# A change to a kernel

A Trainium2 kernel in raw Bass. Each change is traced through the code before it is run; then its result is given, and at the end why.

## The inputs

From the reference program:

~~~python
kernel_name = 'mk_gnn_preln_d2_gnn_r32_1fde11'
~~~

The reference program's inputs, by name, type and shape:

~~~text
x: float32 [50000, 128]
src: int32 [25000]
dst: int32 [25000]
edge_type_4: int32 [25000]
node_type_3: int32 [50000]
L0_gnn_Wk: float32 [3, 128, 128]
L0_gnn_bk: float32 [3, 128]
L0_gnn_Wq: float32 [3, 128, 128]
L0_gnn_bq: float32 [3, 128]
L0_gnn_Wv: float32 [3, 128, 128]
L0_gnn_bv: float32 [3, 128]
L0_gnn_Wa: float32 [3, 128, 128]
L0_gnn_ba: float32 [3, 128]
L0_gnn_rel_pri: float32 [4, 8]
L0_gnn_rel_att: float32 [4, 8, 16, 16]
L0_gnn_rel_msg: float32 [4, 8, 16, 16]
L0_gnn_skip: float32 [3]
L0_gnn_ln_g: float32 [3, 128]
L0_gnn_ln_b: float32 [3, 128]
L1_gnn_W1: float32 [128, 128]
L1_gnn_b1: float32 [128]
L1_gnn_W2: float32 [128, 128]
L1_gnn_b2: float32 [128]
~~~

## The kernel

This version passes the check below. Parts that the changes do not touch are left out, as marked.

~~~python
from contextlib import ExitStack
import concourse.bass as bass
from concourse import mybir
F32 = mybir.dt.float32
BF16 = mybir.dt.bfloat16
FP16 = mybir.dt.float16
I32 = mybir.dt.int32
ALU = mybir.AluOpType
ACT = mybir.ActivationFunctionType
AX = mybir.AxisListType
P = 128
D = 128
N = 50000
E = 25000
TYPES = 3
RELS = 4
HEADS = 8
DK = D // HEADS
ET = -(-E // P)
EP = ET * P
HALF = ET // 2
U = 4
EG = ET // U
NT = -(-N // P)
NP = NT * P
# ... lines 26 to 35 stand in the diff
NW = 131
C_RA, C_NA, C_SO, C_SI, C_IDX, C_RSTD, C_NMR, C_TYPE = 128, 129, 130, 131, 132, 133, 134, 135
NJ = 4
NGR = -(-NT // NJ)
SKIP = 100000
RESET = -1.0e38
NB = 14
NC = ET // NB
BH = NB * HEADS
BC = NC * P
HW = 2 * (NB - 1) * HEADS + HEADS
EPS = 1e-5
SPLIT = 3
K9 = TYPES * SPLIT
CW = 129
# ... lines 51 to 56 stand in the diff
                       rel_msg, skip, ln_g, ln_b, W1, b1, W2, b2, out):
    top = ExitStack()
    with top, nc.allow_non_contiguous_dma(reason="small parameter and index lists"):
        def dram(name, shape, dt):
            return nc.dram_tensor(name, shape, dt, kind="Internal").ap()
        xt = dram("xt", [NP, RW], F32)
        xd_rows = dram("xd_rows", [EP, NW], F32)
# ... lines 64 to 70 stand in the diff
        keep_row = dram("keep_row", [EP], BF16)
        dst_pad = dram("dst_pad", [EP + P], I32)
        src_pad = dram("src_pad", [EP + P], I32)
        et_pad = dram("et_pad", [EP + P], I32)
        type_pad = dram("type_pad", [NP], I32)
        def sb_in(ctx):
            return lambda name, shape, dt: ctx.enter_context(nc.sbuf_tensor(name, shape, dt))
        def ps_in(ctx):
            return lambda name, shape, dt: ctx.enter_context(nc.psum_tensor(name, shape, dt))
        def sem_in(ctx):
            return lambda name: ctx.enter_context(nc.semaphore(name))
        def phase_sems(prefix=""):
            held = []
            def take(name):
                held.append(nc.alloc_semaphore(prefix + name))
                return held[-1]
            def clear():
                nc.all_engine_barrier()
                nc.clear_and_free_semaphores(held)
                nc.all_engine_barrier()
            return take, clear
        sb, sem = sb_in(top), sem_in(top)
# ... lines 93 to 96 left out
        kk9 = sb("kk9", [P, K9], F32)
        typ9 = sb("typ9", [K9, 1], F32)
        a3 = sb("a3", [P, TYPES], F32)
# ... lines 100 to 120 left out
        def aggregate(st, tmp, mean, var, link):
            nc.vector.tensor_tensor(tmp[:, 0], st[:, :, 1], st[:, :, 4], ALU.add)
            nc.vector.tensor_tensor(tmp[:, 1], st[:, :, 1], st[:, :, 4], ALU.subtract)
            link(nc.vector.tensor_tensor(tmp[:, 2], st[:, :, 2], st[:, :, 5], ALU.add))
            nc.vector.tensor_scalar(mean, tmp[:, 0], 0.5, None, ALU.mult)
            nc.vector.tensor_scalar(tmp[:, 2], tmp[:, 2], 1.0 / D, EPS, ALU.mult, ALU.add)
            link(nc.vector.scalar_tensor_tensor(tmp[:, 1], tmp[:, 1], 0.25, tmp[:, 1], ALU.mult, ALU.mult))
            return nc.vector.tensor_tensor(var, tmp[:, 1], tmp[:, 2], ALU.add)
        turn = {}
        def settle(eng, name):
            if name not in turn:
                turn[name] = sem(f"turn_{name}")
            eng.sem_inc(turn[name], 1)
        def sort_edges():
            with ExitStack() as ctx:
                lb = sb_in(ctx)
                ls, clear = phase_sems("sort_")
# ... lines 138 to 151 left out
                with nc.Block() as block:
                    @block.sync
                    def _(sp):
                        sp.dma_start(all_i[:], dst_pad[1:1 + P].partition_broadcast(P)).then_inc(row_in, 16)
                        with sp.Fori(1, ET) as t:
                            sp.wait_ge(row_set, t)
                            settle(sp, "sp")
                            sp.dma_start(all_i[:], dst_pad[bass.ds(t * P + 1, P)].partition_broadcast(P)).then_inc(row_in, 16)
                    @block.scalar
                    def _(act):
                        for k, pad in enumerate((dst_pad, src_pad, et_pad)):
                            act.dma_start(col_i[:, k], pad[1:1 + EP].rearrange("(t p) -> p t", p=P)).then_inc(cols_in, 16)
                    @block.tensor
                    def _(pe):
                        pe.wait_ge(cols_in, 48)
                        pe.nop()
                    @block.gpsimd
                    def _(pool):
                        pool.memset(earlier[:], 1.0).then_inc(tri, 1)
                        pool.wait_ge(tri, 1)
                        pool.affine_select(out=earlier[:], in_=earlier[:], compare_op=ALU.is_ge, fill=0.0, base=-1,
                                           pattern=[[-1, P]], channel_multiplier=1).then_inc(tri, 1)
                        with pool.Fori(0, ET) as t:
                            pool.wait_ge(ready, t + 1)
                            settle(pool, "pool")
                            for k, pad in enumerate((dst_pad, src_pad, et_pad)):
                                pool.indirect_dma_start(out=pad.rearrange("(n o) -> n o", o=1),
                                                        out_offset=bass.IndirectOffsetOnAxis(ap=place[:], axis=0),
                                                        in_=moved[:, k:k + 1], in_offset=None).then_inc(sent, 16)
                        pool.wait_ge(sent, 48 * ET)
                    @block.vector
                    def _(dve):
                        with dve.Fori(0, ET) as t:
                            dve.wait_ge(row_in, t * 16 + 16)
                            dve.tensor_scalar(all_f[:, bass.ds(t * P, P)], all_i[:], 0.5, None, ALU.add).then_inc(row_set, 1)
# ... lines 187 to 190 left out
                        def tile(t, first):
                            n = [0]
                            def link(ins):
                                n[0] += 1
                                ins.then_inc(step_v, 1)
                                dve.wait_ge(step_v, t * K + n[0])
# ... lines 197 to 205 left out
                            dve.sem_inc(ready, 1)
# ... lines 207 to 212 left out
        with ExitStack() as ctx:
            lb, lp = sb_in(ctx), ps_in(ctx)
            ls, clear = phase_sems("list_")
# ... lines 216 to 227 left out
            with nc.Block() as block:
                @block.sync
                def _(sp):
                    for pad, given in ((dst_pad, dst), (src_pad, src), (et_pad, edge_type)):
                        sp.dma_start(pad[1:1 + E].rearrange("(a b) -> a b", b=25),
                                     given.rearrange("(a b) -> a b", b=25)).then_inc(padded, 16)
                    sp.wait_ge(pads_set, 3)
                    for pad, k in ((dst_pad, 0), (src_pad, 0), (et_pad, 1)):
                        sp.dma_start(pad[0:1].rearrange("(o b) -> o b", o=1), pad_i[:, 1, 0:1]).then_inc(padded, 16)
                        sp.dma_start(pad[1 + E:EP + 3].rearrange("(o b) -> o b", o=1),
                                     pad_i[:, k, 0:EP + 2 - E]).then_inc(padded, 16)
                    sp.dma_start(type_pad[0:N].rearrange("(a b) -> a b", b=50),
                                 node_type.rearrange("(a b) -> a b", b=50)).then_inc(padded, 16)
                    sp.dma_start(type_pad[N:NP].rearrange("(o b) -> o b", o=1), pad_i[:, 1, 1:1 + NP - N]).then_inc(padded, 16)
                    sp.wait_ge(padded, 16 * 11)
                    for k in range(2):
                        sp.dma_start(pair_i[:, k], dst_pad[1 + k:1 + k + EP].rearrange("(p t) -> p t", p=P)).then_inc(pairs_in, 16)
                @block.gpsimd
                def _(pool):
                    pool.memset(pad_i[:, 0], N).then_inc(pads_set, 1)
                    pool.memset(pad_i[:, 1, 0:1], -1).then_inc(pads_set, 1)
                    pool.memset(pad_i[:, 1, 1:P], 0).then_inc(pads_set, 1)
                @block.vector
                def _(dve):
                    dve.memset(ones[:], 1.0).then_inc(falls_step, 1)
                    dve.wait_ge(pairs_in, 32)
                    dve.tensor_copy(pair_f[:], pair_i[:]).then_inc(falls_step, 1)
                    dve.wait_ge(falls_step, 2)
                    dve.tensor_tensor(falls[:], pair_f[:, 0], pair_f[:, 1], ALU.is_gt).then_inc(falls_step, 1)
                    dve.wait_ge(falls_step, 3)
                    dve.reduce_sum(falls_p[:], falls[:], AX.X).then_inc(falls_step, 1)
                    dve.wait_ge(summed, 1)
                    dve.tensor_copy(count[:], total[:]).then_inc(falls_step, 1)
                    dve.wait_ge(falls_step, 5)
                @block.tensor
                def _(pe):
                    pe.wait_ge(falls_step, 4)
                    nc.tensor.matmul(total[:], falls_p[:], ones[:], start=True, stop=True).then_inc(summed, 1)
# ... lines 266 to 269 left out
        with ExitStack() as ctx:
            lb, lp = sb_in(ctx), ps_in(ctx)
            ls, clear = phase_sems()
            rows = lb("rows", [HALF, 5, 2, P], I32)
# ... lines 274 to 278 left out
            ty_i = lb("ty_i", [P, LO], I32)
            ty_hot = lb("ty_hot", [P, TYPES, LO], BF16)
# ... lines 281 to 286 left out
            rowk = lb("rowk", [K9, 4], F32)
            rowk_i = lb("rowk_i", [K9, 1], I32)
            hot_hi = lb("hot_hi", [P, U, 2, P], BF16)
            hot_lo = lb("hot_lo", [P, U, 2, LO], BF16)
            deg = lb("deg", [P, 2, LO], F32)
            node_f = lb("node_f", [P, LO], F32)
            node_i = lb("node_i", [P, LO], I32)
            cum = lb("cum", [P, LO], F32)
            has = lb("has", [P, LO], F32)
            zero = lb("zero", [P, LO], F32)
            power = lb("power", [P, 2, LO], F32)
            at3 = lb("at3", [P, 3, LO], F32)
            upper = lb("upper", [P, P], F32)
            pri = lb("pri", [P, RELS], F32)
            bias_f = lb("bias_f", [SPLIT, TYPES * 3 * D], F32)
            bias_r = lb("bias_r", [SPLIT, TYPES * 3 * D], F32)
            bias_p = lb("bias_p", [SPLIT, SPLIT, TYPES * 3 * D], BF16)
            tab_f = lb("tab_f", [K9, CW + GW], F32)
            tab_r = lb("tab_r", [K9, CW + GW], F32)
            tab_p = lb("tab_p", [K9, SPLIT, CW + GW], BF16)
# ... lines 307 to 312 stand in the diff
            weights_in = ls("weights_in")
            rel_zero = ls("rel_zero")
            pool_c = ls("pool_c")
            vec = ls("vec")
# ... lines 317 to 322 left out
            tot_ready = ls("tot_ready")
            offs_ready = ls("offs_ready")
            powed = ls("powed")
            deg_ready = ls("deg_ready")
# ... lines 327 to 338 stand in the diff
                        sp.dma_start(rel_row[c * HALF:(c + 1) * HALF], rel_flag[:, :, c]).then_inc(stored, 16)
# ... lines 340 to 349 stand in the diff
                        act.dma_start(w_kv[:, t, 0], Wk[t]).then_inc(weights_in, 16)
                        act.dma_start(w_kv[:, t, 1], Wv[t]).then_inc(weights_in, 16)
                        act.dma_start(w_q[:, t], Wq[t]).then_inc(weights_in, 16)
                        act.dma_start(w_a[:, t], Wa[t]).then_inc(weights_in, 16)
# ... lines 354 to 357 left out
                    act.dma_start(a3[:], skip.partition_broadcast(P)).then_inc(sk_in, 16)
                    for t in range(TYPES):
                        r9 = slice(SPLIT * t, SPLIT * t + SPLIT)
                        act.dma_start(sk9[r9], skip[t:t + 1].partition_broadcast(SPLIT)).then_inc(sk_in, 16)
                        act.dma_start(tab_f[r9, 0:D], ba[t].partition_broadcast(SPLIT)).then_inc(weights_in, 16)
                        act.dma_start(tab_f[r9, CW:CW + D], ln_g[t].partition_broadcast(SPLIT)).then_inc(weights_in, 16)
                        act.dma_start(tab_f[r9, CW + D:CW + GW], ln_b[t].partition_broadcast(SPLIT)).then_inc(weights_in, 16)
                        at = 2 * D * t
                        act.dma_start(bias_f[:, at:at + D], bk[t].partition_broadcast(SPLIT)).then_inc(weights_in, 16)
                        act.dma_start(bias_f[:, at + D:at + 2 * D], bv[t].partition_broadcast(SPLIT)).then_inc(weights_in, 16)
                        at = 2 * D * TYPES + D * t
                        act.dma_start(bias_f[:, at:at + D], bq[t].partition_broadcast(SPLIT)).then_inc(weights_in, 16)
# ... lines 370 to 374 left out
                        act.dma_start(pri[hs, :], rel_pri[:, h].partition_broadcast(DK)).then_inc(weights_in, 16)
                    act.wait_ge(sk_in, 16 * 4)
                    nc.scalar.activation(a3[:], a3[:], ACT.Exp, scale=-1.0).then_inc(exps, 1)
# ... lines 378 to 383 stand in the diff
                    pool.memset(rel_v[:], 0.0).then_inc(rel_zero, 1)
                    pool.memset(ident[:], 0.0).then_inc(pool_c, 1)
                    pool.memset(identb[:], 0.0).then_inc(pool_c, 1)
# ... lines 387 to 391 left out
                    pool.affine_select(out=upper[:], in_=upper[:], compare_op=ALU.is_ge, fill=0.0, base=-1,
                                       pattern=[[1, P]], channel_multiplier=-1).then_inc(pool_c, 1)
                    pool.iota(iota_i[:], [[1, LO]], base=0, channel_multiplier=0).then_inc(pool_c, 1)
# ... lines 395 to 400 stand in the diff
                    def link(ins):
                        n[0] += 1
                        ins.then_inc(vec, 1)
                        dve.wait_ge(vec, n[0])
                    dve.memset(zero[:], 0.0).then_inc(vec, 1)
                    dve.memset(ones3[:], 1.0).then_inc(vec, 1)
                    n[0] = 2
                    dve.wait_ge(pool_c, 10)
                    dve.tensor_copy(iota_h[:], iota_i[:]).then_inc(vec, 1)
                    dve.tensor_copy(iota3[:], iota_i[:, 0:4]).then_inc(vec, 1)
                    dve.tensor_copy(kk9[:], kk_i[:]).then_inc(vec, 1)
# ... lines 412 to 417 stand in the diff
                    dve.wait_ge(rows_in, 16 * 5)
                    link(dve.tensor_copy(rowf[:], rows[:]))
                    link(dve.tensor_tensor(flag[:, 1], rowf[:, 0], rowf[:, 1], ALU.is_equal))
                    link(dve.tensor_copy(keep_flag[:], flag[:, 1]))
                    link(dve.tensor_tensor(flag[:, 2], rowf[:, 0], rowf[:, 2], ALU.is_equal))
                    for r in range(RELS):
                        link(dve.tensor_scalar(rel_flag[:, r], rowf[:, 4], float(r), None, ALU.is_equal))
# ... lines 425 to 427 left out
                    for c in range(2):
                        dve.tensor_copy(cols[:, :, c * HALF:(c + 1) * HALF], tp[c][:]).then_inc(vec, 1)
                    n[0] += 2
                    dve.wait_ge(vec, n[0])
                    for to, k in ((ends_i[:, :, 1], 0), (out_i[:], 1), (ends_i[:, :, 0], 2)):
                        dve.tensor_copy(to, cols[:, k]).then_inc(vec, 1)
                    n[0] += 3
                    dve.wait_ge(ty_in, 16)
                    for t in range(TYPES):
                        dve.tensor_scalar(ty_hot[:, t], ty_i[:], float(t), None, ALU.is_equal).then_inc(ty_ready, 1)
# ... lines 438 to 441 left out
                    def hot(g, first, last):
                        for u in range(U):
                            t = g * U + u
                            if not first:
                                dve.wait_ge(hists, t - U + 1)
                            for s in range(2):
                                dve.tensor_scalar(hot_hi[:, u, s], iota_h[:, 0:P], hilo[:, s, 0, bass.ds(t, 1)], None,
                                                  ALU.is_equal).then_inc(hots, 1)
                                dve.tensor_scalar(hot_lo[:, u, s], iota_h[:], hilo[:, s, 1, bass.ds(t, 1)], None,
                                                  ALU.is_equal).then_inc(hots, 1)
                    edge_groups(dve, hot)
                    dve.wait_ge(exps, 2)
                    link(dve.tensor_scalar_add(a3[:], a3[:], 1.0))
                    link(dve.reciprocal(a3[:], a3[:]))
                    link(dve.tensor_scalar_add(sk9[:], sk9[:], 1.0))
                    link(dve.reciprocal(sk9[:], sk9[:]))
                    dve.wait_ge(weights_in, 16 * (16 + 18 + 3 * HEADS))
                    link(dve.tensor_scalar(pri[:], pri[:], DK ** -0.5, None, ALU.mult))
                    for r in range(RELS):
# ... lines 461 to 466 stand in the diff
                        link(dve.tensor_copy(p[:, 0], f[:]))
                        link(dve.tensor_tensor(r[:], f[:], p[:, 0], ALU.subtract))
                        link(dve.tensor_copy(p[:, 1], r[:]))
# ... lines 470 to 472 left out
                        for k in range(SPLIT):
                            link(dve.tensor_scalar(rowk[0:rows_n, 2:3], rowk[0:rows_n, part:part + 1], float(k), None, ALU.is_equal))
# ... lines 475 to 481 left out
                    dve.tensor_scalar_min(has[:], hist[1][:], 1.0).then_inc(vec, 1)
                    n[0] += 1
                    link(dve.tensor_tensor_scan(cum[:], hist[1][:], zero[:], 0.0, ALU.add, ALU.add))
                    dve.sem_inc(tot_ready, 1)
# ... lines 486 to 489 left out
                    link(dve.tensor_tensor(at3[:, 2], cum[:], node_f[:], ALU.add))
                    dve.wait_ge(powed, 1)
                    link(dve.reciprocal(power[:], power[:]))
                    link(dve.tensor_tensor(at3[:, 0:2], power[:], power[:], ALU.mult))
                    link(dve.tensor_tensor(at3[:, 0:2], at3[:, 0:2], deg[:], ALU.mult))
# ... lines 495 to 500 stand in the diff
                    pe.wait_ge(flags_ready, 1)
                    for c in range(2):
                        for k, at in enumerate((0, 1, 3, 4)):
                            nc.tensor.transpose(tp[c][:, k], rowf[:, at, c], ident[0:HALF, 0:HALF]).then_inc(tps, 1)
                    def product(g, first, last):
                        for u in range(U):
                            t = g * U + u
                            pe.wait_ge(hots, 4 * t + 4)
                            for s in range(2):
                                m = nc.tensor.matmul(hist[s][:], hot_hi[:, u, s], hot_lo[:, u, s],
                                                     start=first and u == 0, stop=last and u == U - 1)
                            m.then_inc(hists, 1)
# ... lines 513 to 632 stand in the diff
        msg_all = ab("msg_all", [P, EP], F32)
        what = ab("what", [BH, BC], F32)
        att_all = what
        def place_of(s):
            return (s % NB) * NC + s // NB
        with ExitStack() as ctx:
            lb = lambda n, shape, dt: ctx.enter_context(nc.sbuf_tensor(f"att_{n}", shape, dt))
            lp = lambda n, shape, dt: ctx.enter_context(nc.psum_tensor(f"att_{n}", shape, dt))
            ls, clear = phase_sems("att_")
            RX, RM, RN, RO, RB = 6, 4, 6, 5, 6
            xsd = lb("xsd", [P, RX, 2, RW], F32)
            hh = lb("hh", [P, 2, 2, D], F32)
            hm = lb("hm", [P, 2, 2, TYPES, P], F32)
            typesT = lb("typesT", [K9, 4, 2, P], BF16)
            mask_in_t = lb("mask_in_t", [P, RM, 2, TYPES, P], BF16)
# ... lines 648 to 665 left out
            mh = lb("mh4", [P, 2, NJ], F32)
# ... lines 667 to 702 left out
            with nc.Block() as block:
                @block.gpsimd
                def _(pool):
                    pool.memset(headw[:], 1.0).then_inc(made, 1)
                    pool.memset(mh[:], -0.5).then_inc(made, 1)
# ... lines 708 to 713 left out
                    for s in range(STEPS):
                        if on(s):
# ... lines 716 to 721 left out
                            for k in range(2):
                                pool.indirect_dma_start(
                                    out=xsd[:, v, k, :], out_offset=None, in_=xt,
                                    in_offset=bass.IndirectOffsetOnAxis(ap=ends_i[:, n, k:k + 1], axis=0)).then_inc(got[v], 16)
                        k = s - 2
                        if on(k):
                            v = k % RX
                            pool.wait_ge(got[v], k // RX * 32 + 32)
                            pool.tensor_copy(ats[:, place_of(k)], xsd[:, v, :, C_SO:C_IDX + 1]).then_inc(ats_ready, 1)
# ... lines 731 to 741 left out
                        if s % 2 == 0 and 0 <= c < NGR + 3:
# ... lines 743 to 756 left out
                            pool.tensor_tensor(nrs[b][:], nve[:], mh[:], ALU.pow).then_inc(rs_done, 1)
                @block.sync
                def _(sp):
                    for t in range(TYPES):
                        at = 2 * D * TYPES + D * t
                        sp.dma_start(bias9[SPLIT * t:SPLIT * t + SPLIT, 0:2], bias3[:, 2 * D * t:2 * D * (t + 1)].rearrange("k (a d) -> k a d", a=2)).then_inc(bias_in, 16)
                        sp.dma_start(bias9[SPLIT * t:SPLIT * t + SPLIT, 2], bias3[:, at:at + D]).then_inc(bias_in, 16)
                    def node_load(g):
                        n0, j = g * NJ * P, jn(g)
                        if g >= RN:
                            sp.wait_ge(r2_done, g - RN + 1)
                        sp.dma_start(nxr[g % RN][:, 0:j], xt[n0:n0 + j * P].rearrange("(p j) w -> p j w", p=P)[:, :, 0:NW]).then_inc(nx_in[g % RN], 16)
                        if g >= RO:
                            sp.wait_ge(gb_ready, 2 * (g - RO) + 2)
                        sp.dma_start(noh[g % RO][:, 0:j * P], node_hot[:, n0:n0 + j * P]).then_inc(noh_in[g % RO], 16)
                    for s in range(STEPS):
# ... lines 773 to 782 left out
                        if on(k):
                            n = place_of(k)
                            sp.wait_ge(types_out, k + 1)
                            sp.dma_start(type_row[n].rearrange("(e t) p -> t e p", e=2), typesT[0:K9:SPLIT, k % 4]).then_inc(trow_out[k % 4], 16)
# ... lines 787 to 800 left out
                        if s % 2 == 1 and og(g):
                            n0, j = g * NJ * P, jn(g)
                            sp.wait_ge(not_done, 2 * g + 2)
                            rows = (min(N, n0 + j * P) - n0) // j
                            sp.dma_start(out[n0:n0 + rows * j].rearrange("(p j) d -> p j d", j=j), not_[g % 2][0:rows, 0:j]).then_inc(not_out[g % 2], 16)
                        g = (s - 12) // 2
                        if s % 2 == 0 and og(g):
                            n0, j = g * NJ * P, jn(g)
                            sp.wait_ge(nhs_done, 2 * g + 2)
                            sp.dma_start(ta[EP + n0:EP + n0 + j * P].rearrange("(p j) d -> p j d", p=P), nhs[g % 2][:, 0:j]).then_inc(nhs_out[g % 2], 16)
# ... lines 811 to 816 left out
                def _(act):
                    for s in range(STEPS):
                        k = s - 8
                        if on(k):
                            n = place_of(k)
                            act.wait_ge(km_ready, k + 1)
                            nc.scalar.activation(msg_all[:, n * P:(n + 1) * P], msgp[:, 0], ACT.Copy).then_inc(msg_done, 1)
                        k = s - 3
                        if on(k):
# ... lines 826 to 829 left out
                            nc.scalar.activation(typesT[:, k % 4], tT[:, 0:2], ACT.Copy).then_inc(types_out, 1)
# ... lines 831 to 882 left out
                def _(pe):
                    pe.wait_ge(made, 4)
                    pe.wait_ge(bias_in, 16 * 2 * TYPES)
                    for s in range(STEPS):
# ... lines 887 to 952 left out
                        if on(k):
# ... lines 954 to 957 left out
                            at = (NB - 1 - b) * HEADS
# ... lines 959 to 1065 left out
        with ExitStack() as ctx:
            lb = lambda n, shape, dt: ctx.enter_context(nc.sbuf_tensor(f"soft_{n}", shape, dt))
            lp = lambda n, shape, dt: ctx.enter_context(nc.psum_tensor(f"soft_{n}", shape, dt))
            ls, clear = phase_sems("soft_")
# ... lines 1070 to 1085 left out
                def _(sp):
                    for b in range(NB):
                        sp.dma_start(keepc[b * HEADS:(b + 1) * HEADS], keep_row[b * BC:(b + 1) * BC].partition_broadcast(HEADS)).then_inc(keep_in, 16)
                @block.gpsimd
                def _(pool):
                    pool.memset(expand[:], 1.0).then_inc(made, 1)
                    pool.wait_ge(made, 1)
                    pool.affine_select(out=expand[:], in_=expand[:], compare_op=ALU.is_ge, fill=0.0, base=DK - 1,
                                       pattern=[[-P, NB], [-1, P]], channel_multiplier=DK).then_inc(made, 1)
                    pool.wait_ge(made, 2)
                    pool.affine_select(out=expand[:], in_=expand[:], compare_op=ALU.is_ge, fill=0.0, base=0,
                                       pattern=[[P, NB], [1, P]], channel_multiplier=-DK).then_inc(made, 1)
                    pool.wait_ge(made, 3)
                @block.tensor
                def _(pe):
                    pe.wait_ge(ends_ready, 1)
                    nc.tensor.matmul(rowp[0][:, 0], top_m[:, BC:BC + 1], ident[0:BH, 0:BH], start=True, stop=True)
                    nc.tensor.matmul(rowp[0][:, 1], preset[:, BC - 1:BC], ident[0:BH, 0:BH], start=True, stop=True).then_inc(rows_ready, 1)
                    pe.wait_ge(line_ready, 1)
                    nc.tensor.matmul(colp[0][:], carry_b[:], one[:], start=True, stop=True).then_inc(col_ready, 1)
                    pe.wait_ge(ends_ready, 2)
                    nc.tensor.matmul(rowp[1][:, 0], total[:, BC:BC + 1], ident[0:BH, 0:BH], start=True, stop=True)
                    nc.tensor.matmul(rowp[1][:, 1], dhat[:, BC - 1:BC], ident[0:BH, 0:BH], start=True, stop=True).then_inc(rows_ready, 1)
                    pe.wait_ge(line_ready, 2)
                    nc.tensor.matmul(colp[1][:], carry_b[:], one[:], start=True, stop=True).then_inc(col_ready, 1)
                @block.scalar
                def _(act):
                    act.wait_ge(exp_ready, 1)
                    nc.scalar.activation(expd[:], expd[:], ACT.Exp).then_inc(exp_ready, 1)
# ... lines 1115 to 1117 left out
                    def link(ins):
                        n[0] += 1
                        ins.then_inc(ready, 1)
                        dve.wait_ge(ready, n[0])
# ... lines 1122 to 1160 left out
        with ExitStack() as ctx:
            lb = lambda n, shape, dt: ctx.enter_context(nc.sbuf_tensor(f"edge_{n}", shape, dt))
            lp = lambda n, shape, dt: ctx.enter_context(nc.psum_tensor(f"edge_{n}", shape, dt))
            ls, clear = phase_sems("edge_")
# ... lines 1165 to 1168 left out
            xr = [lb(f"xr{b}", [P, G, NW], F32) for b in four]
# ... lines 1170 to 1176 left out
            st = lb("st", [P, 2, G, 6], F32)
            mv = [[lb(f"mv{k}{b}", [P, G, 2], F32) for b in two] for k in two]
            ve = [[lb(f"ve{k}{b}", [P, G], F32) for b in two] for k in two]
            rstd = [[lb(f"rstd{k}{b}", [P, G], F32) for b in two] for k in two]
            nmr = [[lb(f"nmr{k}{b}", [P, G], F32) for b in two] for k in two]
            sc3 = [lb(f"sc3{b}", [P, G], F32) for b in two]
            mh = lb("mh", [P, G], F32)
# ... lines 1184 to 1192 left out
            wa_set, half_set = ls("wa_set"), ls("half_set")
# ... lines 1194 to 1202 left out
            with nc.Block() as block:
                @block.sync
                def _(sp):
                    def load(g):
                        if g >= 4:
                            sp.wait_ge(nm2, g - 3)
                        sp.dma_start(xr[g % 4][:], xd_rows[g * GC:(g + 1) * GC].rearrange("(t p) w -> p t w", p=P)).then_inc(xr_in[g % 4], 16)
                        if g >= 3:
                            sp.wait_ge(pg_ready, (g - 2) * 2)
                        for k in range(SPLIT):
                            sp.dma_start(oh[g % 3][k:K9:SPLIT].rearrange("t (n e) -> t n e", e=P),
                                         type_row[g * G:(g + 1) * G, TYPES:2 * TYPES].rearrange("n t e -> t n e")).then_inc(oh_in[g % 3], 16)
# ... lines 1215 to 1311 left out
                def _(pe):
                    def spread(g, ck):
                        j0, j1 = CK[ck]
                        at = (g * G + j0) * P % BC
# ... lines 1316 to 1362 left out
                def _(dve):
                    for t in range(TYPES):
                        dve.tensor_scalar(w_a[:, t], w_a[:, t], a3[:, t:t + 1], None, ALU.mult).then_inc(wa_set, 1)
                    def gathered(g, ck):
                        j0, j1 = CK[ck]
                        w = (j1 - j0) * P
                        at = (g * G + j0) * P
# ... lines 1370 to 1376 left out
                        before = 0.0 if i == 0 else msg_all[:, at - 1:at]
# ... lines 1378 to 1393 left out
                    stats = [0]
# ... lines 1395 to 1434 left out
        R = 14
# ... lines 1436 to 1438 left out
        def conv_phase(second):
            name = "conv2" if second else "conv1"
            ctx = ExitStack()
            with ctx:
                def lb(n, shape, dt):
                    return ctx.enter_context(nc.sbuf_tensor(f"{name}_{n}", shape, dt))
                def lp(n, shape, dt):
                    return ctx.enter_context(nc.psum_tensor(f"{name}_{n}", shape, dt))
                ls, clear = phase_sems(name + "_")
# ... lines 1448 to 1458 left out
                stored = [ls(f"stored{u}") for u in range(R)]
# ... lines 1460 to 1462 left out
                with nc.Block() as block:
# ... lines 1464 to 1502 left out
                    def _(act):
                        for n in range(ET):
                            if second:
                                act.wait_ge(got[n % R], n // R * 16 + 16)
                                nc.scalar.activation(row[:, n % R], row[:, n % R], ACT.Copy, scale=ats[:, n:n + 1, 0, 0]).then_inc(scaled, 1)
                            else:
                                act.wait_ge(v_ready, n + 1)
                                nc.scalar.activation(res[:, n % R], res[:, n % R], ACT.Relu).then_inc(res_ready, 1)
# ... lines 1511 to 1528 left out
                    def _(dve):
# ... lines 1530 to 1532 left out
                        for n in range(ET + 2):
                            if n < ET:
# ... lines 1535 to 1539 left out
                                if n == 0:
                                    before = 0.0
                                else:
                                    dve.wait_ge(s_ready, n)
                                    before = sT[:, (n - 1) % R, P - 1:P]
# ... lines 1545 to 1583 left out
~~~

## The check

Each version is built for the chip and then run in the instruction-level simulator with its race detector on. The run must end, and the outputs must be finite and agree with the reference within bounds. A version can fail by a data race, a semaphore race, a deadlock, NaN or inf, wrong values, a read of memory that it has not written, or a refusal by the build. The simulator fills memory that was never written with NaN and refuses most reads of bytes that still belong to an earlier tile.

## Change 1, to the kernel above

~~~diff
--- before.py
+++ after.py
@@ -26,10 +26,9 @@
 LO = NT
 NG = 17
 NGROUPS = NT // NG
-GN = NG * P
-LASTN = N - (NGROUPS - 1) * GN
-LASTFULL = LASTN // NG
-LASTREST = LASTN - LASTFULL * NG
+TAIL = N - (P - 1) * LO
+RAGGED = TAIL // NG
+XB = 9
 TG = 7
 TGROUPS = ET // TG
 RW = 144
@@ -51,6 +50,8 @@
 GW = 256
 assert ET == NB * NC and NC % 7 == 0 and NGR * 2 == ET and (N - (NGR - 1) * NJ * P) % (NT - (NGR - 1) * NJ) == 0
 assert ET == 2 * HALF and ET == U * EG and NT == NG * NGROUPS and ET == TG * TGROUPS
+def type_cols(rows):
+    return rows[:, :, C_TYPE:C_TYPE + K9]
 def bcast(ap, shape):
     return ap.to_broadcast(shape)
 def hgt_then_graphconv(nc, x, src, dst, edge_type, node_type, Wk, bk, Wq, bq, Wv, bv, Wa, ba, rel_pri, rel_att,
@@ -64,7 +65,6 @@
         ta = dram("ta", [EP + NP, D], F32)
         t1 = dram("t1", [EP + 1, D], F32)
         x1_rows = dram("x1_rows", [EP, D], F32)
-        attr = dram("attr", [3, NP], F32)
         type_row = dram("type_row", [ET, 2 * TYPES, P], BF16)
         node_hot = dram("node_hot", [K9, NP], BF16)
         rel_row = dram("rel_row", [ET, RELS, P], BF16)
@@ -307,6 +307,13 @@
             sk9 = lb("sk9", [K9, 1], F32)
             t1d = lb("t1d", [1, D], F32)
             tp = [lp(f"tp{i}", [P, 4, HALF], F32) for i in range(2)]
+            xr = [lb(f"xr{b}", [P, NG, RW], F32) for b in range(XB)]
+            st = [lb(f"st{b}", [P, NG, 6], F32) for b in range(2)]
+            mv = [lb(f"mv{b}", [P, NG], F32) for b in range(2)]
+            ve = [lb(f"ve{b}", [P, NG], F32) for b in range(2)]
+            mh = lb("mh", [P, NG], F32)
+            tmp = lb("tmp", [P, 3, NG], F32)
+            om = lb("om", [P, LO], F32)
             hist = [lp(f"hist{i}", [P, LO], F32) for i in range(2)]
             offs = lp("offs", [P, 1], F32)
             rows_in = ls("rows_in")
@@ -327,12 +334,42 @@
             flags_ready = ls("flags_ready")
             stored = ls("stored")
             ty_in, ty_ready = ls("ty_in"), ls("ty_ready")
+            loaded = [ls(f"loaded{b}") for b in range(XB)]
+            written = [ls(f"written{b}") for b in range(XB)]
+            kinds_set, t1d_set, half_set, pad_set = ls("kinds_set"), ls("t1d_set"), ls("half_set"), ls("pad_set")
+            type_done, so_done, var_ready, rstd_ready, row_ready = (
+                ls("type_done"), ls("so_done"), ls("var_ready"), ls("rstd_ready"), ls("row_ready"))
+            AHEAD = XB - 3
+            xt_g = xt.rearrange("(p l) w -> p l w", p=P)
             with nc.Block() as block:
                 @block.sync
                 def _(sp):
                     for k, (pad, at) in enumerate(((dst_pad, 1), (dst_pad, 0), (dst_pad, 2), (src_pad, 1), (et_pad, 1))):
                         sp.dma_start(rows[:, k], pad[at:at + EP].rearrange("(c q r) -> q c r", c=2, q=HALF)).then_inc(rows_in, 16)
                     sp.dma_start(ty_i[:], type_pad.rearrange("(p l) -> p l", p=P)).then_inc(ty_in, 16)
+                    def load(g):
+                        b, l0 = g % XB, g * NG
+                        n = min(max(TAIL - l0, 0), NG)
+                        if g >= XB:
+                            sp.wait_ge(written[b], g // XB * 16)
+                        if n == NG:
+                            sp.dma_start(xr[b][:, :, 0:D], x_rows(0, P, l0, NG)).then_inc(loaded[b], 16)
+                        else:
+                            sp.wait_ge(pad_set, g - RAGGED + 1)
+                            sp.dma_start(xr[b][0:P - 1, :, 0:D], x_rows(0, P - 1, l0, NG)).then_inc(loaded[b], 16)
+                            if n:
+                                sp.dma_start(xr[b][P - 1:P, 0:n, 0:D], x_rows(P - 1, P, l0, n)).then_inc(loaded[b], 16)
+                    def x_rows(p0, p1, l0, n):
+                        if p1 == P:
+                            p1 = P - 1
+                            if p0 == p1:
+                                at = p0 * LO + l0
+                                return x[at:at + n].rearrange("(p l) d -> p l d", p=1)
+                            at = p0 * LO + l0
+                            return bass.AP(x.tensor, x.offset + at * D, [[LO * D, P], [D, n], [1, D]])
+                        return x[p0 * LO:p1 * LO].rearrange("(p l) d -> p l d", l=LO)[:, l0:l0 + n]
+                    for g in range(XB):
+                        load(g)
                     sp.wait_ge(flags_ready, 1)
                     sp.dma_start(keep_row.rearrange("(c q r) -> q c r", c=2, q=HALF), keep_flag[:]).then_inc(stored, 16)
                     for c in range(2):
@@ -340,10 +377,11 @@
                     sp.wait_ge(ty_ready, 3)
                     for k in range(SPLIT):
                         sp.dma_start(node_hot.rearrange("(t k) (p l) -> k p t l", k=SPLIT, p=P)[k], ty_hot[:]).then_inc(stored, 16)
-                    sp.wait_ge(deg_ready, 1)
-                    for k in range(3):
-                        sp.dma_start(attr[k].rearrange("(p l) -> p l", p=P), at3[:, k]).then_inc(stored, 16)
-                    sp.wait_ge(stored, 16 * 9)
+                    sp.wait_ge(t1d_set, 1)
+                    sp.dma_start(t1[EP:EP + 1], t1d[:]).then_inc(stored, 16)
+                    for g in range(XB, NGROUPS):
+                        load(g)
+                    sp.wait_ge(stored, 16 * 7)
                 @block.scalar
                 def _(act):
                     for t in range(TYPES):
@@ -378,6 +416,24 @@
                     nc.scalar.activation(sk9[:], sk9[:], ACT.Exp, scale=-1.0).then_inc(exps, 1)
                     act.wait_ge(tot_ready, 1)
                     nc.scalar.activation(power[:], deg[:], ACT.Sqrt).then_inc(powed, 1)
+                    act.wait_ge(deg_ready, 1)
+                    def degrees(g):
+                        b = g % XB
+                        if g >= XB:
+                            act.wait_ge(written[b], g // XB * 16)
+                        nc.scalar.activation(xr[b][:, :, C_SO:C_IDX + 1].rearrange("p j k -> p k j"), at3[:, :, g * NG:(g + 1) * NG],
+                                             ACT.Copy).then_inc(so_done, 1)
+                    for g in range(AHEAD):
+                        degrees(g)
+                    for g in range(NGROUPS):
+                        act.wait_ge(so_done, g + 1)
+                        act.wait_ge(type_done, g + 1)
+                        act.wait_ge(row_ready, g + 1)
+                        act.dma_start(xt_g[:, g * NG:(g + 1) * NG], xr[g % XB][:]).then_inc(written[g % XB], 16)
+                        if g + AHEAD < NGROUPS:
+                            degrees(g + AHEAD)
+                    for b in range(XB):
+                        act.wait_ge(written[b], 16 * ((NGROUPS - b + XB - 1) // XB))
                 @block.gpsimd
                 def _(pool):
                     pool.memset(rel_k[:], 0.0).then_inc(rel_zero, 1)
@@ -395,6 +451,27 @@
                     pool.iota(kk_i[:], [[1, TYPES], [0, SPLIT]], base=0, channel_multiplier=0).then_inc(pool_c, 1)
                     pool.iota(row_i[:], [[1, 1]], base=0, channel_multiplier=1).then_inc(pool_c, 1)
                     pool.iota(node_i[:], [[1, LO]], base=EP, channel_multiplier=LO).then_inc(pool_c, 1)
+                    pool.memset(mh[:], -0.5).then_inc(half_set, 1)
+                    pool.wait_ge(half_set, 1)
+                    pool.wait_ge(ty_in, 16)
+                    pool.wait_ge(kinds_set, 1)
+                    def kinds(g):
+                        b = g % XB
+                        if g >= XB:
+                            pool.wait_ge(written[b], g // XB * 16)
+                        pool.tensor_tensor(type_cols(xr[b][:]),
+                                           ty_i[:, g * NG:(g + 1) * NG].rearrange("p (j o) -> p j o", o=1).to_broadcast([P, NG, K9]),
+                                           kk9[:].rearrange("p (o t) -> p o t", o=1).to_broadcast([P, NG, K9]),
+                                           ALU.is_equal).then_inc(type_done, 1)
+                        if g >= RAGGED:
+                            pool.memset(xr[b][96:P, :, 0:D], 0.0).then_inc(pad_set, 1)
+                    for g in range(AHEAD):
+                        kinds(g)
+                    for g in range(NGROUPS):
+                        pool.wait_ge(var_ready, g + 1)
+                        pool.tensor_tensor(xr[g % XB][:, :, C_RSTD], ve[g % 2][:], mh[:], ALU.pow).then_inc(rstd_ready, 1)
+                        if g + AHEAD < NGROUPS:
+                            kinds(g + AHEAD)
                 @block.vector
                 def _(dve):
                     n = [0]
@@ -412,6 +489,7 @@
                     dve.tensor_copy(node_f[:], node_i[:]).then_inc(vec, 1)
                     n[0] += 4
                     link(dve.tensor_copy(rowk[:, 0:1], row_i[:]))
+                    dve.sem_inc(kinds_set, 1)
                     link(dve.tensor_scalar(rowk_i[:], rowk[:, 0:1], -1.0, 1.0 / SPLIT, ALU.add, ALU.mult))
                     link(dve.tensor_copy(typ9[:], rowk_i[:]))
                     link(dve.scalar_tensor_tensor(rowk[:, 1:2], typ9[:], -float(SPLIT), rowk[:, 0:1], ALU.mult, ALU.add))
@@ -461,6 +539,11 @@
                         link(dve.tensor_scalar(rel_k[:, r], rel_k[:, r], pri[:, r:r + 1], None, ALU.mult))
                     link(dve.tensor_scalar_max(rb2_all[:], b2_all[:], 0.0))
                     link(dve.tensor_scalar_max(t1d[:], b1_all[0:1], 0.0))
+                    dve.sem_inc(t1d_set, 1)
+                    link(dve.tensor_scalar(om[:], ty_hot[:, 0], a3[:, 0:1], None, ALU.mult))
+                    link(dve.scalar_tensor_tensor(om[:], ty_hot[:, 1], a3[:, 1:2], om[:], ALU.mult, ALU.add))
+                    link(dve.scalar_tensor_tensor(om[:], ty_hot[:, 2], a3[:, 2:3], om[:], ALU.mult, ALU.add))
+                    link(dve.tensor_scalar(om[:], om[:], -1.0, 1.0, ALU.mult, ALU.add))
                     link(dve.tensor_scalar(tab_f[:, 0:D], tab_f[:, 0:D], sk9[:], None, ALU.mult))
                     link(dve.tensor_scalar(tab_f[:, D:CW], sk9[:], -1.0, 1.0, ALU.mult, ALU.add))
                     for f, r, p, o, part in ((bias_f, bias_r, bias_p, bias3, 0), (tab_f, tab_r, tab_p, tab9, 1)):
@@ -495,6 +578,28 @@
                     link(dve.tensor_scalar(at3[:, 0:2], at3[:, 0:2], -0.5, 1.5, ALU.mult, ALU.add))
                     link(dve.tensor_tensor(at3[:, 0:2], at3[:, 0:2], power[:], ALU.mult))
                     dve.sem_inc(deg_ready, 1)
+                    def finish(g):
+                        b = g % XB
+                        oms = om[:, g * NG:(g + 1) * NG]
+                        dve.wait_ge(rstd_ready, g + 1)
+                        link(dve.scalar_tensor_tensor(xr[b][:, :, C_NMR], mv[g % 2][:], -1.0, xr[b][:, :, C_RSTD], ALU.mult, ALU.mult))
+                        dve.tensor_tensor(xr[b][:, :, C_RA], xr[b][:, :, C_RSTD], oms, ALU.mult).then_inc(vec, 1)
+                        n[0] += 1
+                        dve.tensor_tensor(xr[b][:, :, C_NA], xr[b][:, :, C_NMR], oms, ALU.mult).then_inc(row_ready, 1)
+                    for g in range(NGROUPS):
+                        b = g % XB
+                        parts = 2 if 0 < TAIL - g * NG < NG else 1
+                        before = sum(2 if 0 < TAIL - h * NG < NG else 1 for h in range(g) if h % XB == b)
+                        dve.wait_ge(loaded[b], (before + parts) * 16)
+                        if g >= 2:
+                            dve.wait_ge(row_ready, g - 1)
+                        for j in range(NG):
+                            m = dve.bn_stats(st[g % 2][:, j], xr[b][:, j, 0:D])
+                        link(m)
+                        aggregate(st[g % 2], tmp, mv[g % 2][:], ve[g % 2][:], link).then_inc(var_ready, 1)
+                        if g >= 1:
+                            finish(g - 1)
+                    finish(NGROUPS - 1)
                 @block.tensor
                 def _(pe):
                     pe.wait_ge(pool_c, 6)
@@ -513,120 +618,6 @@
                     edge_groups(pe, product)
                     pe.wait_ge(tot_ready, 1)
                     nc.tensor.matmul(offs[:], upper[:], cum[:, LO - 1:LO], start=True, stop=True).then_inc(offs_ready, 1)
-            with nc.Block() as block:
-                @block.sync
-                def _(sp):
-                    sp.dma_start(t1[EP:EP + 1], t1d[:]).then_inc(stored, 16)
-                    sp.wait_ge(stored, 16 * 10)
-            clear()
-        def node_groups(eng, body):
-            body(0, 0, True, False)
-            body(1, 1, True, False)
-            with eng.Fori(1, (NGROUPS - 1) // 2) as i:
-                body(2 * i, 0, False, False)
-                body(2 * i + 1, 1, False, False)
-            body(NGROUPS - 1, 0, False, True)
-        with ExitStack() as ctx:
-            lb = sb_in(ctx)
-            ls, clear = phase_sems()
-            xr = [lb(f"xr{b}", [P, NG, RW], F32) for b in range(2)]
-            ar = [lb(f"ar{b}", [P, 3, NG], F32) for b in range(2)]
-            ty = [lb(f"ty{b}", [P, NG], I32) for b in range(2)]
-            st = [lb(f"st{b}", [P, NG, 6], F32) for b in range(2)]
-            mv = [lb(f"mv{b}", [P, NG], F32) for b in range(2)]
-            ve = [lb(f"ve{b}", [P, NG], F32) for b in range(2)]
-            mh = lb("mh", [P, NG], F32)
-            tmp = lb("tmp", [P, 3, NG], F32)
-            am = lb("am", [P, NG, TYPES], F32)
-            om = lb("om", [P, NG], F32)
-            half_set = ls("half_set")
-            loaded = [ls(f"loaded{b}") for b in range(2)]
-            written = [ls(f"written{b}") for b in range(2)]
-            stats = ls("stats")
-            var_ready = ls("var_ready")
-            rstd_ready = ls("rstd_ready")
-            row_ready = ls("row_ready")
-            pad_set = ls("pad_set")
-            with nc.Block() as block:
-                @block.sync
-                def _(sp):
-                    def load(g, b, first, last):
-                        if not first:
-                            sp.wait_ge(written[b], wr(g, b))
-                        if not last:
-                            sp.dma_start(xr[b][:, :, 0:D], x[bass.ds(g * GN, GN)].rearrange("(p j) d -> p j d", p=P)).then_inc(loaded[b], 16)
-                            sp.dma_start(ty[b][:], node_type[bass.ds(g * GN, GN)].rearrange("(p j) -> p j", p=P)).then_inc(loaded[b], 16)
-                        else:
-                            sp.wait_ge(pad_set, 1)
-                            n0 = g * GN
-                            n1 = n0 + LASTFULL * NG
-                            sp.dma_start(xr[b][0:LASTFULL, :, 0:D], x[n0:n1].rearrange("(p j) d -> p j d", j=NG)).then_inc(loaded[b], 16)
-                            sp.dma_start(xr[b][LASTFULL:LASTFULL + 1, 0:LASTREST, 0:D], x[n1:N].rearrange("(p j) d -> p j d", p=1)).then_inc(loaded[b], 16)
-                            sp.dma_start(ty[b][0:LASTFULL], node_type[n0:n1].rearrange("(p j) -> p j", j=NG)).then_inc(loaded[b], 16)
-                            sp.dma_start(ty[b][LASTFULL:LASTFULL + 1, 0:LASTREST], node_type[n1:N].rearrange("(p j) -> p j", p=1)).then_inc(loaded[b], 16)
-                        sp.dma_start(ar[b][:], attr[:, bass.ds(g * GN, GN)].rearrange("k (p j) -> p k j", p=P)).then_inc(loaded[b], 16)
-                    def wr(g, b):
-                        return (g - b) * 8
-                    node_groups(sp, load)
-                @block.scalar
-                def _(act):
-                    def write(g, b, first, last):
-                        act.wait_ge(row_ready, g + 1)
-                        act.dma_start(xt[bass.ds(g * GN, GN)].rearrange("(p j) w -> p j w", p=P), xr[b][:]).then_inc(written[b], 16)
-                    node_groups(act, write)
-                    act.wait_ge(written[0], 16 * (NGROUPS // 2 + 1))
-                    act.wait_ge(written[1], 16 * (NGROUPS // 2))
-                @block.gpsimd
-                def _(pool):
-                    pool.memset(mh[:], -0.5).then_inc(half_set, 1)
-                    pool.wait_ge(half_set, 1)
-                    def rstd(g, b, first, last):
-                        pool.wait_ge(var_ready, g + 1)
-                        settle(pool, "pool")
-                        pool.tensor_tensor(xr[b][:, :, C_RSTD], ve[b][:], mh[:], ALU.pow).then_inc(rstd_ready, 1)
-                    node_groups(pool, rstd)
-                @block.vector
-                def _(dve):
-                    def norm(g, b, first, last):
-                        if last:
-                            dve.wait_ge(written[b], 16 * (g // 2))
-                            dve.memset(xr[b][:], 0.0).then_inc(stats, 1)
-                            dve.memset(ty[b][:], 0).then_inc(stats, 1)
-                            dve.wait_ge(stats, 11 * g + 2)
-                            dve.sem_inc(pad_set, 1)
-                        s0 = g * 11 + (2 if last else 0)
-                        dve.wait_ge(loaded[b], (g - b) * 24 + (16 * 5 if last else 48))
-                        for j in range(NG):
-                            i = dve.bn_stats(st[b][:, j], xr[b][:, j, 0:D])
-                        i.then_inc(stats, 1)
-                        dve.wait_ge(stats, s0 + 1)
-                        k = [s0 + 1]
-                        def link(ins):
-                            k[0] += 1
-                            ins.then_inc(stats, 1)
-                            dve.wait_ge(stats, k[0])
-                        aggregate(st[b], tmp, mv[b][:], ve[b][:], link).then_inc(var_ready, 1)
-                        dve.tensor_tensor(xr[b][:, :, C_TYPE:C_TYPE + K9],
-                                          ty[b][:].rearrange("p (j o) -> p j o", o=1).to_broadcast([P, NG, K9]),
-                                          kk9[:].rearrange("p (o t) -> p o t", o=1).to_broadcast([P, NG, K9]),
-                                          ALU.is_equal).then_inc(stats, 1)
-                        dve.tensor_copy(xr[b][:, :, C_SO:C_IDX + 1].rearrange("p j k -> p k j"), ar[b][:]).then_inc(stats, 1)
-                        dve.wait_ge(stats, s0 + 5)
-                        dve.tensor_tensor(am[:], xr[b][:, :, C_TYPE:C_TYPE + K9].rearrange("p j (t k) -> p j t k", k=SPLIT)[:, :, :, 0],
-                                          a3[:].rearrange("p (o t) -> p o t", o=1).to_broadcast([P, NG, TYPES]), ALU.mult).then_inc(stats, 1)
-                        dve.wait_ge(stats, s0 + 6)
-                        dve.reduce_sum(om[:], am[:], AX.X).then_inc(stats, 1)
-                        dve.wait_ge(stats, s0 + 7)
-                        dve.tensor_scalar(om[:], om[:], -1.0, 1.0, ALU.mult, ALU.add).then_inc(stats, 1)
-                        dve.wait_ge(rstd_ready, g + 1)
-                        dve.scalar_tensor_tensor(xr[b][:, :, C_NMR], mv[b][:], -1.0, xr[b][:, :, C_RSTD], ALU.mult,
-                                                 ALU.mult).then_inc(stats, 1)
-                        dve.wait_ge(stats, s0 + 9)
-                        dve.tensor_tensor(xr[b][:, :, C_RA], xr[b][:, :, C_RSTD], om[:], ALU.mult).then_inc(stats, 1)
-                        dve.tensor_tensor(xr[b][:, :, C_NA], xr[b][:, :, C_NMR], om[:], ALU.mult).then_inc(stats, 1)
-                        dve.wait_ge(stats, s0 + 11)
-                        dve.sem_inc(row_ready, 1)
-                    node_groups(dve, norm)
             clear()
         att_ctx = ExitStack()
         ab = sb_in(att_ctx)
~~~

### Trace

1. Hunks in order.
 - Constants: GN and LASTN go. TAIL = 50000 − 127·391 = 343, RAGGED = 343//17 = 20, XB = 9.
 - `type_cols` names columns 135:144. DRAM `attr` goes.
 - New SBUF buffers: xr0..8, st, mv, ve, mh, tmp, om. New semaphores: loaded/written ×9, kinds_set, t1d_set, half_set, pad_set, type_done, so_done, var_ready, rstd_ready, row_ready. AHEAD = 6.
 - sync: x loads, the t1 store, `stored` end count 7.
 - scalar: `degrees` copies at3 into columns 130..132, then stores xt.
 - gpsimd: mh, `kinds`, tail memset, pow.
 - vector: kinds_set, t1d_set, om, statistics, `finish`.
 - The old second Block and the whole old node phase go.

2. Are the addresses of the x loads right? LO = 391, NG = 17, 23 groups.
 - For g = 0, n = min(343, 17) = 17, so `x_rows(0, P, 0, 17)` sets p1 = 127 and returns the AP `[[LO * D, P], [D, n], [1, D]]`, which covers rows p·391+0..16.
 - For g = 19, l0 = 323; partition 127 ends at row 49657+339 = 49996, inside N.
 - For g = 20, l0 = 340 and n = 3. The first piece slices x[0:49657] over 127 partitions. The second has p0 = p1 = 127 and takes x[49997:50000].
 - For g = 21 and 22, n = 0, so only the 127-partition piece runs, ending at l = 390.
 No access leaves x.

3. Is every byte of each xr slot written before the xt store? Columns 0:128 come from the load, 128 and 129 from `finish`, 130..132 from `degrees`, 133 from pow, 134 from `finish`, 135..143 from `kinds`; the sum is 144 = RW. In groups 20..22 partition 127 is not fully loaded, but `pool.memset(xr[b][96:P, :, 0:D], 0.0)` fills partitions 96..127. The load follows it through `sp.wait_ge(pad_set, g - RAGGED + 1)`, which is 1, 2, 3. The memset and the overwriting DMA are therefore ordered.

4. Do the loaded counts agree? For g = 2, before = 0 and parts = 1, giving 16. For g = 11 the value is 32. For g = 20, before = 2 and parts = 2, giving 64; the sync side posts 16+16+32 = 64. Groups 21 and 22 have a non-positive remainder, so one part each: g = 22 on slot 4 needs 48, from groups 4, 13, 22. The Trainium skill's DMA page says that only the full count means all data landed. Both pieces of group 20 are waited for together, and g = 11's load cannot start before written[2] reaches 16.

5. Slot reuse: can an engine touch slot b early? The wait for g is `written[b], g // XB * 16`: 16 for g = 9, 32 for g = 20. Sync, scalar and pool each carry it. Vector has none, but its loaded wait follows sync's. Pow on slot g comes after kinds(g) in pool's program. The store of g+9 needs so_done, type_done and row_ready of g+9, all behind those waits, so a wait for 16 is met only by the first store's increments.

6. Can the rings deadlock? Scalar runs degrees(0..5), then store 0 needs row_ready 1.
 - Vector at g = 0 posts var_ready 1 and at g = 1 var_ready 2, then finish(0) waits rstd_ready 1. Pool has given kinds(0..5) and answers var_ready 1. Row_ready becomes 1, and store 0 goes out.
 - Middle: pool at g = 3 calls kinds(9) and waits for store 0, whose row_ready came in vector's iteration 1. Scalar's degrees(9) comes after store 3 was issued.
 - Late: kinds(20) runs at pool g = 14 and waits for store 11, which needs finish(11) in vector iteration 12; var_ready 15 came from iteration 14. Load(20) then goes.
 - Last: finish(22) follows the loop; its rstd is served at pool g = 22.
 - Scalar's closing waits: slot 0 expects 31//9 = 3 stores, slot 4 27//9 = 3, slot 5 26//9 = 2, which match.
 No cycle appears.

7. Does the earlier prologue wait on anything later? Sync's first nine loads have no waits. It then needs flags_ready and ty_ready, then `t1d_set`, which vector posts after weights and histograms. Scalar reaches its deg_ready wait only after weights, exps and powed, which are what vector needs before deg_ready. Pool's kinds_set wait comes after its printed constants, and vector's `pool_c, 10` does not depend on it. `stored` is 1+2+3+1 = 7, so 16·7 is right.

8. Is kk9 complete for pool? `tensor_copy(kk9[:], ...)` is followed by `link(dve.tensor_copy(rowk...))`, which waits for the whole vec count, and only then does kinds_set rise. ty_i is covered by `pool.wait_ge(ty_in, 16)`. The `kinds` operands are int32 and fp32, all in SBUF with no PSUM, as GpSimd requires; types 0..2 are exact in fp32. The comparison with kk9 was done by vector before. Whether this engine takes a mixed-dtype is_equal the Trainium skill does not say, so a little doubt stays.

9. Vector double buffers. Iteration g writes st, mv, ve of g%2 while finish(g−1) uses the other. At iteration g, finish(g−2) has run, and it waited rstd_ready g−1, so pool's read of ve for g−2 is over; `dve.wait_ge(row_ready, g - 1)` adds the row's completion. mean's write is followed by a link wait before finish reads it. The seventeen bn_stats are followed by one link on the last; vector is strict FIFO. The skill's vector page warns of a same-engine read after write without a wait; here the wait on the last one stands between.

10. Does row_ready cover C_RA? C_RA increments vec and C_NA, issued next, increments row_ready; both read only columns that a link or wait has settled. The FIFO engine finishes C_RA first. The vec count takes C_RA into n[0], so the following link waits for the right total.

11. om: three ty_hot terms times a3, then 1 − om, each linked, with a3 already the sigmoid after `exps`. It equals the removed reduce over types. Padding nodes have type 0 from type_pad, as the old memset gave. The layout p·391+l is shared by ty_i, at3, om and xt_g, so each node keeps its own row. at3[:, 2] holds integers below 2^24, and a scalar Copy in fp32 keeps them. at3 is complete at deg_ready by links.

12. Space: nine xr slots take 9·9792 = 88128 bytes, and the other new buffers a few KiB. The printed buffers of this context come to roughly 75 KiB and the resident weights look like some 25 KiB, below 208 KiB; the total cannot be formed exactly from the printed lines. PSUM is unchanged. The closing `clear()` comes after scalar has waited for all stores, so xt's later gather is ordered.

13. Weighing: no certain fault was met. Open points are the mixed-dtype comparison on pool, unseen buffer sizes, and `bass.AP(x.tensor, x.offset ...)`, which needs x to be an AP. The riskiest new access is the ragged load over the pool memset, closed by `sp.wait_ge(pad_set, g - RAGGED + 1)`. The forecast is that the version passes.

Verdict before the run: it passes the check (chance of passing: 80 in 100).

### Result

The version was refused by the build.

~~~text
AssertionError: tensor_tensor on nc.gpsimd: is_equal with in0 dt.int32, in1 dt.float32 and out dt.float32 has no Pool-engine datapath: with a floating-point out the Pool engine runs only pow, or add, subtract and mult on floating-point inputs (neuron-cc: NCC_IBIR766 "the Pool engine only supports pow/add/subtract/mult for float TensorTensor", or NCC_IXCG966 / NCC_IXCG083 when in0 is a 32- or 64-bit integer); use nc.vector.tensor_tensor
  line 1571, in kernel: hgt_then_graphconv(nc, *args)
  line 437, in hgt_then_graphconv: @block.gpsimd
  line 469, in _: kinds(g)
  line 462, in kinds: pool.tensor_tensor(type_cols(xr[b][:]),
~~~

## Trying a fix

The build refuses `tensor_tensor` on `nc.gpsimd`: `is_equal` with in0 int32, in1 float32 and out float32 has no Pool datapath. Those are `ty_i`, `kk9` and the `type_cols` view of `xr` in `kinds`, which the change moved from vector to pool. Step 8 left the dtypes open, but the operation itself is barred: with a float output Pool runs only pow, or add, subtract and mult on float inputs, so casting `ty_i` alone would not help. The comparison can return to vector, where the removed phase ran it with these dtypes, and must still post `type_done` once per group. After the `loaded` wait the slot is free there, because sync waited for `written` before loading. Pool keeps its waits, tail memset and pow; the printed Pool pow calls are allowed.

~~~diff
--- before.py
+++ after.py
@@ -460,8 +460,4 @@
                         if g >= XB:
                             pool.wait_ge(written[b], g // XB * 16)
-                        pool.tensor_tensor(type_cols(xr[b][:]),
-                                           ty_i[:, g * NG:(g + 1) * NG].rearrange("p (j o) -> p j o", o=1).to_broadcast([P, NG, K9]),
-                                           kk9[:].rearrange("p (o t) -> p o t", o=1).to_broadcast([P, NG, K9]),
-                                           ALU.is_equal).then_inc(type_done, 1)
                         if g >= RAGGED:
                             pool.memset(xr[b][96:P, :, 0:D], 0.0).then_inc(pad_set, 1)
@@ -592,4 +588,8 @@
                         before = sum(2 if 0 < TAIL - h * NG < NG else 1 for h in range(g) if h % XB == b)
                         dve.wait_ge(loaded[b], (before + parts) * 16)
+                        dve.tensor_tensor(type_cols(xr[b][:]),
+                                          ty_i[:, g * NG:(g + 1) * NG].rearrange("p (j o) -> p j o", o=1).to_broadcast([P, NG, K9]),
+                                          kk9[:].rearrange("p (o t) -> p o t", o=1).to_broadcast([P, NG, K9]),
+                                          ALU.is_equal).then_inc(type_done, 1)
                         if g >= 2:
                             dve.wait_ge(row_ready, g - 1)
~~~

Vector takes this comparison, as the removed phase shows. `type_done` still rises 23 times, and store g waits for g + 1, posted in vector iteration g, before `row_ready` g + 1, so no new cycle arises. `ty_i` and `kk9` were already waited for on vector, and no buffer is added. The remaining risk is a race, space or access fault that the build refusal hid; the nine-slot rotation is the main suspect, but its waits appear complete. Chance of passing: 82 in 100.

The patched version failed with a data race.

~~~text
RaceCondition: Serialization hazard (Pool instruction with Q7 core 6 writing SBUF partitions 96-111 then Pool instruction with Q7 core 0 writing SBUF partitions 96-111): the earlier instruction is Pool instruction #36 and engine Pool is only synchronized with Pool instructions through #34 when the current instruction issues; two Q7 cores both reading, or both writing, the same 16 SBUF partitions at the same time can corrupt data and hang the Pool engine (seen on trn2 hardware). Make the Pool engine wait for the earlier instruction's completion before it issues the current one.
Earlier instruction:
I-678 :  PL TensorTensor wait:S[var_ready]>=15 out=[dt.float32@xr5_set+133:[[2448, 128], [144, 17]]] in=[dt.float32@ve0_set:[[17, 128], [1, 17]], dt.float32@mh_set:[[17, 128], [1, 17]]] op=AluOpType.pow  update:S[rstd_ready]++1
Current instruction:
[cut]
~~~

### A second try, on top of the first

The first fault is gone: the version builds and runs up to the Pool pow of group 14 (`var_ready` >= 15, output `xr5` column 133). Another fault that the refusal hid now shows. The current instruction is cut, but after that pow pool calls `kinds(20)`, so it is likely `pool.memset(xr[b][96:P, :, 0:D], 0.0)` on slot 2. Q7 cores are counted from the operand's start partition: core 6 writes partitions 96-111 for the pow, core 0 for the memset, and nothing makes pool wait for the pow. The slots differ, yet the hazard is by partition. The same clash stands between each tail memset and the next pow, for groups 20 to 22. Starting the memset at partition 0 gives every partition one core in both. The loads follow `pad_set`, so they overwrite the extra zeros; waits would be needed on both sides.

~~~diff
--- before.py
+++ after.py
@@ -461,5 +461,5 @@
                             pool.wait_ge(written[b], g // XB * 16)
                         if g >= RAGGED:
-                            pool.memset(xr[b][96:P, :, 0:D], 0.0).then_inc(pad_set, 1)
+                            pool.memset(xr[b][:, :, 0:D], 0.0).then_inc(pad_set, 1)
                     for g in range(AHEAD):
                         kinds(g)
~~~

With start partition 0 the memset and the pows before and after it split the partitions over the same cores, so both orders of the clash close. The wider memset touches only columns 0 to 127, after `written` and before the loads that wait for `pad_set`, and each of them refills partitions 0 to 126. No count changes. What remains is a fault in the ragged groups or later, not yet reached, or a clash in left-out pool lines. Chance of passing: 88 in 100.

The patched version passed the check.

The run confirms both repairs in simulation; the patched version was not run on a chip. The patch cures both faults and gives up the move of the comparison to Pool. Pool's `pool.wait_ge(ty_in, 16)` and `pool.wait_ge(kinds_set, 1)` stay but guard nothing there now. The nine-slot rotation, the main suspect of the first try, was not at fault: the race lay between the tail memset and Pool's neighbouring `pow`, which write different slots. The second cause guessed the left-out current instruction.

## Why change 1 failed

The rule for the refusal comes from the message: what Pool accepts depends on the op together with its dtypes. Before the change the vector engine made the comparison, and the only `tensor_tensor` that Pool ran in that phase was the `pow`.

The second fault has its own rule. Queue order on Pool does not hold one core back for another. Before the change the padding was cleared by `dve.memset(xr[b][:], 0.0)` on the vector engine, so Pool had no operand there with another start. With equal start partitions, each partition stays with one core from instruction to instruction.

On a chip. The build refuses this version, so no program exists and nothing reaches a chip.

The trace in hindsight. Step 8 met the comparison and let it go. It wrote "types 0..2 are exact in fp32", which answers a question of value rather than of legality, and "The comparison with kk9 was done by vector before". Step 13 carried the point under a forecast of passing.

What was assumed is that an op legal on the vector engine is legal on Pool. The printed diff showed the move: the deleted call begins `dve.tensor_tensor`, the new one `pool.tensor_tensor`. Every `tensor_tensor` printed on Pool in the passing code is a `pow`.

Step 3 ordered the tail memset against the load that follows it, and step 5 placed Pool's `pow` after `kinds` by program order. Neither compared start partition 96 with the start partition 0 of the neighbouring `pow`. The run after the first patch reported that race, and the patched version removes it by starting the memset at partition 0.

The counts in steps 2, 4 and 6 hold, and so does the 88128 bytes of step 12. Its "roughly 75 KiB" for the printed buffers does not: the declarations printed for that context add up to about 57 KiB. The slip is on the high side and has no part in either fault.

To carry over. When a change moves a `tensor_tensor` from the vector engine to Pool, check the op together with all three dtypes against what Pool accepts: with a floating-point out that is only `pow`, or add, subtract and mult on floating-point inputs, so an `is_equal` is refused at build. When a change puts any compute instruction on Pool, compare its start partition with those of the Pool instructions around it. Where different starts bring two cores both to read, or both to write, the same 16 partitions, give the instructions the same start or make Pool wait for the earlier one's completion.
